# A change to a kernel

A Trainium2 kernel in Tile for eight cores. Each change is traced through the code before it is run; then its result is given, and at the end why.

## The inputs

From the reference program:

~~~python
kernel_name = 'mk_flamingo_gated_d1_seqx_r4_d9c9ec'
~~~

The reference program's inputs, by name, type and shape, before any split over the cores:

~~~text
x: bfloat16 [4, 512, 512]
ctx_1024: bfloat16 [4, 512, 256]
g_xattn: bfloat16 [1]
g_ffn: bfloat16 [1]
L0_xattn_Wq: bfloat16 [128, 256]
L0_xattn_bq: bfloat16 [128]
L0_xattn_Wk: bfloat16 [128, 256]
L0_xattn_bk: bfloat16 [128]
L0_ffn_Wr: bfloat16 [64, 512]
L0_ffn_router_bias: bfloat16 [64]
L0_ffn_affinity: bfloat16 [64, 4]
L0_ffn_te_W1: bfloat16 [256, 512]
L0_ffn_te_b1: bfloat16 [256]
L0_ffn_te_W2: bfloat16 [4, 256]
L0_ffn_te_b2: bfloat16 [4]
L0_ffn_Wg: bfloat16 [64, 512, 128]
L0_ffn_Wu: bfloat16 [64, 512, 128]
L0_ffn_Wd: bfloat16 [64, 128, 512]
L0_ffn_Sg: bfloat16 [2, 512, 512]
L0_ffn_Su: bfloat16 [2, 512, 512]
L0_ffn_Sd: bfloat16 [2, 512, 512]
~~~

## The kernel

This version passes the check below. Lines that stand in the diff are not repeated here, as marked.

~~~python
import numpy as np
import concourse.bass as bass
from concourse import mybir
from concourse.libnrt import (
    PhysicalAddress,
    get_dma_mask_from_physical,
    logical_to_physical_core_id,
)
from concourse.kernels.custom_comms.operand import DstId, remote_transfer
from concourse.masks import make_identity
dt = mybir.dt
BF, FH, F32 = dt.bfloat16, dt.float16, dt.float32
ACT = mybir.ActivationFunctionType
ALU = mybir.AluOpType
AX = mybir.AxisListType
ENG = mybir.EngineType
NT = 4
P = 128
EL = 32
CAP = 24
NG = 8
GE = 4
NX = 4
XPOS = 6
LV = -(-P // CAP) - 1
EDGES = (0, 256, 384, 512)
NQ = len(EDGES) - 1
def input_shard_spec():
    b = ("core_a", "core_b")
    return {
        "x": (b, None, None),
        "ctx_1024": (b, None, None),
        "L0_ffn_Wg": ("hbm", None, None),
        "L0_ffn_Wu": ("hbm", None, None),
        "L0_ffn_Wd": ("hbm", None, None),
        "L0_ffn_Sg": ("hbm", None, None),
        "L0_ffn_Su": ("hbm", None, None),
        "L0_ffn_Sd": ("hbm", None, None),
    }
def kernel(tc, ins, outs):
    nc = tc.nc
    with (
        tc.sbuf_pool(name="keep", bufs=1) as keep,
        tc.psum_pool(name="ps", bufs=1) as ps,
        tc.manual_schedule(engines={ENG.PE, ENG.DVE, ENG.Activation}),
    ):
        body(tc, nc, ins, outs[0], keep, ps)
def body(tc, nc, ins, out, keep, ps):
    I = {k.replace("L0_xattn_", "").replace("L0_ffn_", ""): v for k, v in ins.items()}
    sync, act, pool, dve, pe = nc.sync, nc.scalar, nc.gpsimd, nc.vector, nc.tensor
    mid_cm = tc.sbuf_pool(name="mid", bufs=1)
    mid = mid_cm.__enter__()
    attn_cm = tc.sbuf_pool(name="attn", bufs=1)
    ap = attn_cm.__enter__()
    def PT(shape, dtype, tag):
        return ps.tile(shape, dtype, name=tag, tag=tag, bufs=4 if tag == "acc" else 2)
    def pbc(a, n=P):
        return a.partition_broadcast(n)
    def row(a):
        return a.rearrange("(o n) -> o n", o=1)
    idb = keep.tile([P, P], BF, name="idb")
# ... lines 62 to 79 stand in the diff
    w1_sb = ap.tile([P, 2, 512], BF, name="w1_sb")
    w2_sb = ap.tile([4, 256], BF, name="w2_sb")
    b1_sb = ap.tile([1, 256], BF, name="b1_sb")
    b2_sb = ap.tile([1, 4], BF, name="b2_sb")
    g2 = keep.tile([P, 2], BF, name="g2")
    sync.dma_start(out=g2[:, 0:1], in_=pbc(I["g_xattn"][:]))
    sync.dma_start(out=g2[:, 1:2], in_=pbc(I["g_ffn"][:]))
    sync.dma_start(out=w1_sb[:], in_=I["te_W1"][:, :].rearrange("(c p) d -> p c d", p=P))
    sync.dma_start(out=w2_sb[:], in_=I["te_W2"][:, :])
    sync.dma_start(out=b1_sb[:], in_=row(I["te_b1"][:]))
    sync.dma_start(out=b2_sb[:], in_=row(I["te_b2"][:]))
    mhalf = keep.tile([P, NT], F32, name="mhalf")
    pool.memset(mhalf[:], -0.5)
    h = (pool.partition_id()) % 2
    wr_sb = ap.tile([64, 512], BF, name="wr_sb")
    rb_sb = ap.tile([P, 64], BF, name="rb_sb")
    af_sb = ap.tile([P, 64, 4], BF, name="af_sb")
    for i, off in ((0, h * 32), (1, 32 - h * 32)):
        pool.dma_start(out=wr_sb[i * 32:(i + 1) * 32, :], in_=I["Wr"][bass.ds(off, 32), :])
        pool.dma_start(out=rb_sb[:, i * 32:(i + 1) * 32], in_=pbc(I["router_bias"][bass.ds(off, 32)]))
        pool.dma_start(out=af_sb[:, i * 32:(i + 1) * 32, :], in_=pbc(I["affinity"][bass.ds(off, 32), :]))
    sg_sb = keep.tile([P, 4, 512], BF, name="sg_sb")
    su_sb = keep.tile([P, 4, 512], BF, name="su_sb")
    sd_sb = keep.tile([P, 4, 512], BF, name="sd_sb", tag="sd")
    sync.dma_start(out=sg_sb[:], in_=I["Sg"][0, :, :].rearrange("(p k) f -> p k f", k=4))
    sync.dma_start(out=su_sb[:], in_=I["Su"][0, :, :].rearrange("(p k) f -> p k f", k=4))
    wg_all = keep.tile([P, EL, 4, 128], BF, name="wg_all")
    wu_all = keep.tile([P, EL, 4, 128], BF, name="wu_all")
    wd_all = keep.tile([P, EL, 512], BF, name="wd_all")
    for g in range(NG):
        es = slice(g * GE, (g + 1) * GE)
        sync.dma_start(out=wg_all[:, es], in_=I["Wg"][es, :, :].rearrange("e (p k) f -> p e k f", k=4))
        sync.dma_start(out=wu_all[:, es], in_=I["Wu"][es, :, :].rearrange("e (p k) f -> p e k f", k=4))
        sync.dma_start(out=wd_all[:, es], in_=I["Wd"][es, :, :].rearrange("e f d -> f e d"))
        if g == 0:
            sync.dma_start(out=sd_sb[:], in_=I["Sd"][0, :, :].rearrange("(j p) d -> p j d", p=P))
    ups = keep.tile([P, P], FH, name="ups")
    pool.memset(ups[:], 1.0)
    pool.affine_select(out=ups[:], in_=ups[:], compare_op=ALU.is_gt, fill=0.0, base=0,
                       pattern=[[1, P]], channel_multiplier=-1)
    one1 = keep.tile([P, P], FH, name="one1")
    pool.memset(one1[:], 1.0)
    avg = keep.tile([P, 1], FH, name="avg")
    pool.memset(avg[:], 1.0 / 512)
    ctab = np.zeros((P, 32 + 32 + LV + NX + 40), np.float32)
    ctab[:, :32] = np.where(np.arange(32) < CAP, np.arange(1, 33), -1.0)
    ctab[:, 32:64] = np.arange(32)
    ctab[:, 64:64 + LV] = CAP * np.arange(1, LV + 1)
    ctab[:, 64 + LV:64 + LV + NX] = np.arange(1, NX + 1)
    ctab[:, 64 + LV + NX:] = NX * np.arange(40)
    iota_t = nc.inline_tensor(ctab)
    consts = keep.tile([P, ctab.shape[1]], F32, name="consts")
    pool.dma_start(out=consts[:], in_=iota_t[:, :])
    iota = consts[:, 0:32]
    eidx = consts[:, 32:64]
    lvls = consts[:, 64:64 + LV]
    xidx = consts[:, 64 + LV:64 + LV + NX]
    rnds = consts[:, 64 + LV + NX:]
    flat = keep.tile([P, NT, 512], FH, name="flat")
    flatT = keep.tile([P, 4, 512], FH, name="flatT", tag="fT")
    x1h = keep.tile([P, NT, 512], FH, name="x1h")
    tg = keep.tile([P, 2], F32, name="tg")
    wsel = keep.tile([P, NT, EL], F32, name="wsel")
    pos1 = keep.tile([P, NT, EL], F32, name="pos1")
    cumf = keep.tile([P, LV, EL], F32, name="cumf")
    rbase = keep.tile([P, 1], F32, name="rbase")
    nr_i = keep.tile([1, 1], dt.int32, name="nr_i")
    hsh = keep.tile([P, 4, 512], BF, name="hsh", tag="hsh")
    ctxT = ap.tile([P, 2, 512], BF, name="ctxT")
    wqT = ap.tile([P, 2, P], BF, name="wqT")
    wkT = ap.tile([P, 2, P], BF, name="wkT")
    qT = ap.tile([P, 512], F32, name="qT")
    kT = ap.tile([P, 512], F32, name="kT")
    bqkf = ap.tile([P, 2], F32, name="bqkf")
    pw = PT([P, 4, P], BF, "w")
    for c in range(2):
        pe.transpose(pw[:, c, :], wq_sb[:, c * P:(c + 1) * P], idb[:])
    for c in range(2):
        pe.transpose(pw[:, 2 + c, :], wk_sb[:, c * P:(c + 1) * P], idb[:])
    pcs = []
    for c in range(2):
        pc = PT([P, 4, P], BF, "gu")
        for t in range(NT):
            pe.transpose(pc[:, t, :], ctx_sb[:, t, c * P:(c + 1) * P], idb[:])
        pcs.append(pc)
    act.copy(out=wqT[:], in_=pw[:, 0:2, :])
    dve.tensor_copy(out=wkT[:], in_=pw[:, 2:4, :])
    act.copy(out=ctxT[:, 0, :], in_=pcs[0][:].rearrange("p t f -> p (t f)"))
    dve.tensor_copy(out=ctxT[:, 1, :], in_=pcs[1][:].rearrange("p t f -> p (t f)"))
    dve.tensor_copy(out=bqkf[:], in_=bqk[:])
    pq = PT([P, 512], F32, "w")
    pk = PT([P, 512], F32, "gu")
    for c in range(2):
        pe.matmul(pq[:], lhsT=wqT[:, c, :], rhs=ctxT[:, c, :], start=c == 0, stop=c == 1)
    for c in range(2):
        pe.matmul(pk[:], lhsT=wkT[:, c, :], rhs=ctxT[:, c, :], start=c == 0, stop=c == 1)
    act.activation(out=qT[:], in_=pq[:], func=ACT.Identity, bias=bqkf[:, 0:1])
    dve.tensor_scalar(out=kT[:], in0=pk[:], scalar1=bqkf[:, 1:2], scalar2=None, op0=ALU.add)
    act.activation(out=tg[:], in_=g2[:], func=ACT.Tanh)
    en = []
    for m in range(NT):
        p_ = PT([P, 512], F32, "acc")
        pe.matmul(p_[:], lhsT=qT[:, m * P:(m + 1) * P], rhs=kT[:], start=True, stop=True)
        en.append(p_)
    xln = ap.tile([P, NT, 512], FH, name="xln")
    mv = ap.tile([P, NT, 2], F32, name="mv")
    def ln1_stats(t):
        st = ap.tile([P, 6], F32, name=f"st{t}")
        dve.bn_stats(out=st[:], in_=x_sb[:, t, :])
        dve.bn_aggr(out=mv[:, t, :], in_=st[:])
    rs1_ = ap.tile([P, NT], F32, name="rs1_")
    ve1 = ap.tile([P, NT], F32, name="ve1")
    def ln1_rstd(a, b):
        pool.tensor_scalar(out=ve1[:, a:b], in0=mv[:, a:b, 1], scalar1=1e-5, scalar2=None, op0=ALU.add)
        pool.tensor_tensor(out=rs1_[:, a:b], in0=ve1[:, a:b], in1=mhalf[:, a:b], op=ALU.pow)
    def ln1_apply(t):
        dve.tensor_scalar(out=xln[:, t, :], in0=x_sb[:, t, :], scalar1=mv[:, t, 0:1], scalar2=rs1_[:, t:t + 1],
                          op0=ALU.subtract, op1=ALU.mult)
    attT = ap.tile([P, 4, 512], FH, name="attT")
    xlnT = ap.tile([P, 4, 512], FH, name="xlnT")
    nm = ap.tile([P, NT], F32, name="nm")
    zs = ap.tile([P, NT], F32, name="zs")
    rz = ap.tile([P, NT], F32, name="rz")
    prs, p16s = [], []
    def soft_max(m):
        dve.tensor_reduce(out=nm[:, m:m + 1], in_=en[m][:], axis=AX.X, op=ALU.max, negate=True)
        pr = ap.tile([P, 512], F32, name="pr", tag="pr", bufs=2)
        act.activation(out=pr[:], in_=en[m][:], func=ACT.Exp, bias=nm[:, m:m + 1], accum_out=zs[:, m:m + 1])
        prs.append(pr)
    def soft_scale(m):
        dve.reciprocal(out=rz[:, m:m + 1], in_=zs[:, m:m + 1])
        p16 = ap.tile([P, 512], FH, name="p16", tag="p16", bufs=2)
        dve.tensor_scalar(out=p16[:], in0=prs[m][:], scalar1=rz[:, m:m + 1], scalar2=None, op0=ALU.mult)
        px = PT([P, 4, P], FH, "w")
        for n in range(4):
            pe.transpose(px[:, n, :], p16[:, n * P:(n + 1) * P], idh[:])
        (act.copy if m != 2 else dve.tensor_copy)(out=attT[:, :, m * P:(m + 1) * P], in_=px[:])
    wrT = ap.tile([P, 4, 64], BF, name="wrT")
    w2T = ap.tile([P, 2, 4], BF, name="w2T")
    w1T = ap.tile([P, 4, 2, P], BF, name="w1T")
    def tr_w1(c):
        pw = PT([P, 4, P], BF, "w")
        for k in range(4):
            pe.transpose(pw[:, k, :], w1_sb[:, c, k::4], idb[:])
        act.copy(out=w1T[:, :, c, :], in_=pw[:])
    def tr_wr():
        pw = PT([P, 4, 64], BF, "gu")
        for k in range(4):
            pe.transpose(pw[:, k, :], wr_sb[:, k::4], idb[:64, :64])
        act.copy(out=wrT[:], in_=pw[:])
        pw = PT([P, 2, 4], BF, "gu")
# ... lines 231 to 279 stand in the diff
    def x1_norm(t):
        dve.tensor_scalar(out=flat[:, t, :], in0=x1[:, t, :], scalar1=sx[:, t, 1:2], scalar2=sx[:, t, 3:4],
                          op0=ALU.add, op1=ALU.mult)
        for k in range(4):
            pe.matmul(pmean[:, k:k + 1], lhsT=flat[:, t, k::4], rhs=avg[:], start=t == 0 and k == 0,
                      stop=t == NT - 1 and k == 3, skip_group_check=True)
        px = PT([P, 4, P], FH, "w")
        for k in range(4):
            pe.transpose(px[:, k, :], flat[:, t, k::4], idh[:])
        return px
    def x1_tr(t, px):
        (act.copy if t < 3 else dve.tensor_copy)(out=flatT[:, :, t * P:(t + 1) * P], in_=px[:])
    dve.memset(pmean[:], 0.0)
    x1_sum(0)
# ... lines 294 to 301 stand in the diff
    x1_tr(2, px2)
    px3 = x1_norm(3)
    meanT = ap.tile([P, 4], FH, name="meanT")
    dve.tensor_copy(out=meanT[:], in_=pmean[:])
    ph1 = PT([P, 2], F32, "gu")
    for c in range(2):
        for k in range(4):
            pe.matmul(ph1[:, c:c + 1], lhsT=w1T[:, k, c, :], rhs=meanT[:, k:k + 1], start=k == 0, stop=False)
        pe.matmul(ph1[:, c:c + 1], lhsT=b1_sb[0:1, c * P:(c + 1) * P], rhs=one1[0:1, 0:1], start=False, stop=True)
    h1 = ap.tile([P, 2], FH, name="h1")
    act.activation(out=h1[:], in_=ph1[:], func=ACT.Gelu)
    x1_tr(3, px3)
    afh = ap.tile([P, 64, 4], F32, name="afh")
    pool.tensor_scalar(out=afh[:], in0=af_sb[:], scalar1=0.5, scalar2=None, op0=ALU.mult)
    plg = PT([P, NT, 64], F32, "acc")
    for t in range(NT):
        for k in range(4):
            pe.matmul(plg[:, t, :], lhsT=flatT[:, k, t * P:(t + 1) * P], rhs=wrT[:, k, :], start=k == 0, stop=k == 3)
    ptl = PT([P, 4], F32, "gu")
    for c in range(2):
        pe.matmul(ptl[:], lhsT=h1[:, c:c + 1].to_broadcast([P, P]), rhs=w2T[:, c, :], start=c == 0, stop=False)
    pe.matmul(ptl[:], lhsT=one1[0:1, :], rhs=b2_sb[0:1, :], start=False, stop=True)
    sh_ps = {}
    def shared_mm(j, which, tag):
        w_ = (sg_sb, su_sb)[which]
        p_ = PT([P, 512], F32, tag)
        for k in range(4):
            pe.matmul(p_[:], lhsT=w_[:, k, j * P:(j + 1) * P], rhs=flatT[:, k, :], start=k == 0, stop=k == 3)
        sh_ps[j, which] = p_
    def shared_act(j):
        sl = mid.tile([P, 512], F32, name="sls", tag="sls", bufs=1)
        act.activation(out=sl[:], in_=sh_ps[j, 0][:], func=ACT.Silu)
        dve.scalar_tensor_tensor(out=hsh[:, j, :], in0=sl[:], scalar=tg[:, 1:2], in1=sh_ps[j, 1][:],
                                 op0=ALU.mult, op1=ALU.mult)
    shared_mm(0, 0, "acc")
    shared_mm(0, 1, "acc")
    shared_mm(1, 0, "acc")
    tnm = ap.tile([P, 1], F32, name="tnm")
    dve.tensor_reduce(out=tnm[:], in_=ptl[:], axis=AX.X, op=ALU.max, negate=True)
    te = ap.tile([P, 4], F32, name="te")
    tz = ap.tile([P, 1], F32, name="tz")
# ... lines 343 to 359 stand in the diff
    mloc = mid.tile([P, NT, EL], FH, name="mloc")
# ... lines 361 to 403 stand in the diff
        fl = mid.tile([P, LV, EL], F32, name="fl")
        dve.tensor_tensor(out=fl[:], in0=ce[:].unsqueeze(1).broadcast_to([P, LV, EL]),
                          in1=lvls.unsqueeze(2).broadcast_to([P, LV, EL]), op=ALU.is_gt)
        cu = mid.tile([P, LV, EL], F32, name="cu")
        f2 = fl[:].rearrange("p j e -> p (j e)")
        dve.tensor_tensor_scan(out=cu[:].rearrange("p j e -> p (j e)"), data0=f2, data1=f2, initial=0.0,
                               op0=ALU.add, op1=ALU.max)
        pool.tensor_tensor(out=cumf[:], in0=cu[:], in1=fl[:], op=ALU.mult)
        nrf = mid.tile([P, 40], F32, name="nrf")
        dve.tensor_scalar(out=nrf[:], in0=rnds, scalar1=cu[:, LV - 1, EL - 1:EL], scalar2=None, op0=ALU.is_lt)
        nrs = mid.tile([1, 1], F32, name="nrs")
        dve.tensor_reduce(out=nrs[:], in_=nrf[0:1, :], axis=AX.X, op=ALU.add)
        dve.tensor_copy(out=nr_i[:], in_=nrs[:])
        pool.memset(rbase[:], 0.0)
    attn_cm.__exit__(None, None, None)
    with tc.sbuf_pool(name="moe", bufs=1) as mp:
        rx = [mp.tile([P, 7, NT, EDGES[q + 1] - EDGES[q]], BF, name=f"rx{q}") for q in range(NQ)]
        packs = {}
        def packed(kind, n):
            shape, dtype = ([GE, NT, 32], BF) if kind == "hb" else ([GE, P], FH)
            if n != "f" and n >= 5:
                if kind not in packs:
                    tag = "hsh" if kind == "hb" else "sd"
                    packs[kind] = keep.tile([P, 4] + shape, dtype, name=f"{kind}p", tag=tag)
                    if kind == "hb":
                        pool.memset(packs[kind][:], 0.0)
                return packs[kind][:, n - 5]
            t_ = (mid if n != "f" and n < 2 else mp).tile([P] + shape, dtype, name=f"{kind}{n}")
            if kind == "hb":
                pool.memset(t_[:], 0.0)
            return t_[:]
        def shared_down(t):
            pe.matmul(acc[t][:], lhsT=idh[:], rhs=x1h[:, t, :], start=True, stop=False, skip_group_check=True)
            for j in range(4):
# ... lines 438 to 449 stand in the diff
                for t in range(NT):
                    pe.matmul(px[:, :, t, :], lhsT=flat[:, t, k::4], rhs=self.sel[:, :, t, :CAP],
                              start=True, stop=True)
                (act.copy if k % 2 else dve.tensor_copy)(
                    out=self.XT[:, k].rearrange("p e t s -> p (e t s)"), in_=px[:].rearrange("p e t s -> p (e t s)"))
# ... lines 455 to 467 stand in the diff
                act.activation(out=sl[:], in_=self.pgu[:, 0], func=ACT.Silu)
# ... lines 469 to 484 stand in the diff
                pool.tensor_tensor(
                    out=selw[:], in0=self.sel[:],
                    in1=self.wts.rearrange("p t e -> p e t").unsqueeze(3).broadcast_to([P, GE, NT, 32]),
                    op=ALU.mult)
                pst = PT([P, GE, P], FH, "w")
# ... lines 490 to 507 stand in the diff
            oh = mp.tile([P, NX, LV, EL], FH, name="oh")
            dve.tensor_tensor(out=oh[:], in0=cr[:].unsqueeze(1).broadcast_to([P, NX, LV, EL]),
                              in1=xidx.unsqueeze(2).unsqueeze(3).broadcast_to([P, NX, LV, EL]), op=ALU.is_equal)
            ohe = mp.tile([P, NX, EL], F32, name="ohe")
            dve.tensor_reduce(out=ohe[:], in_=oh[:].rearrange("p x j e -> p x e j"), axis=AX.X, op=ALU.add)
            pool.tensor_tensor(out=oh[:], in0=oh[:],
                               in1=lvls.unsqueeze(1).unsqueeze(3).broadcast_to([P, NX, LV, EL]), op=ALU.mult)
            bx = mp.tile([P, NX], F32, name="bx")
            tmp = mp.tile([P, NX, EL], F32, name="tmpe")
            pool.tensor_tensor(out=tmp[:], in0=ohe[:], in1=eidx.unsqueeze(1).broadcast_to([P, NX, EL]), op=ALU.mult)
            big = mp.tile([P, NT, NX, EL], FH, name="big")
            bigw = mp.tile([P, NT, NX, EL], FH, name="bigw")
            for t in range(NT):
                pool.tensor_tensor(out=big[:, t], in0=ohe[:], in1=pos1[:, t].unsqueeze(1).broadcast_to([P, NX, EL]), op=ALU.mult)
# ... lines 522 to 528 stand in the diff
            exf = mp.tile([1, NX], F32, name="exf")
            dve.tensor_reduce(out=exf[:], in_=tmp[0:1], axis=AX.X, op=ALU.add)
            dve.tensor_copy(out=ex[:], in_=exf[:])
            px_ = mp.tile([P, NT, NX], F32, name="posx")
            wx_ = mp.tile([P, NT, NX], F32, name="wx")
# ... lines 534 to 620 stand in the diff
                first = arm.logical - rank
                def phys(lg_):
                    return logical_to_physical_core_id(lg_ % 128, arm.node_id_4, trn_type="TRN2")
                root = phys(first)
                pa = PhysicalAddress.from_phys(root)
                if rank:
                    cc.remote_dma_fused([remote_transfer(
                        dst_ids=[DstId(rid=pa.rid, pnc=pa.pnc)],
                        dma_engine_mask=get_dma_mask_from_physical(arm.pa.phys, root),
                        remote_sem=cc.sems[q].sem,
                        src=pb[q].rearrange("p t d -> p (t d)"),
                        dst=rx[q][:, rank - 1].rearrange("p t d -> p (t d)"))])
                else:
# ... lines 634 to 674 stand in the diff
~~~

## The check

Each version is built for the chip and then run in the instruction-level simulator with its race detector on. The run must end, and the outputs must be finite and agree with the reference within bounds. A version can fail by a data race, a semaphore race, a deadlock, NaN or inf, wrong values, a read of memory that it has not written, or a refusal by the build. The simulator fills memory that was never written with NaN and refuses most reads of bytes that still belong to an earlier tile. Tile gives a tile its slot at its first write; tiles of one tag take their slots in the order in which the code first writes them, while other ready work may be reordered; a deadlock over slots is found when the kernel is built.

## Change 1, to the kernel above

~~~diff
--- before.py
+++ after.py
@@ -62,18 +62,26 @@
     make_identity(nc, idb[:])
     idh = keep.tile([P, P], FH, name="idh")
     make_identity(nc, idh[:])
-    warm = keep.tile([P, 1], F32, name="warm")
-    dve.memset(warm[:], 0.0)
-    act.activation(out=warm[:], in_=warm[:], func=ACT.Exp)
     ctx_sb = ap.tile([P, NT, 256], BF, name="ctx_sb")
     wq_sb = ap.tile([P, 256], BF, name="wq_sb")
     wk_sb = ap.tile([P, 256], BF, name="wk_sb")
     x_sb = ap.tile([P, NT, 512], BF, name="x_sb")
-    sync.dma_start(out=wq_sb[:], in_=I["Wq"][:, :])
-    sync.dma_start(out=ctx_sb[:], in_=I["ctx_1024"][0, :, :].rearrange("(t p) c -> p t c", p=P))
+    act.dma_start(out=wq_sb[:], in_=I["Wq"][:, :])
     act.dma_start(out=wk_sb[:], in_=I["Wk"][:, :])
     for t in range(0, NT, 2):
+        sync.dma_start(out=ctx_sb[:, t:t + 2], in_=I["ctx_1024"][0, t * P:t * P + 256, :].rearrange("(t p) c -> p t c", p=P))
+    for t in range(0, NT, 2):
         sync.dma_start(out=x_sb[:, t:t + 2], in_=I["x"][0, t * P:t * P + 256, :].rearrange("(t p) c -> p t c", p=P))
+    warm = keep.tile([P, 1], F32, name="warm")
+    dve.memset(warm[:], 0.0)
+    act.activation(out=warm[:], in_=warm[:], func=ACT.Exp)
+    zero = ap.tile([P, 512], BF, name="zero")
+    dve.memset(zero[:], 0.0)
+    def keep_warm(n, tag="acc"):
+        pz = PT([P, 512], F32, tag)
+        for _ in range(n):
+            pe.matmul(pz[:], lhsT=zero[:, :P], rhs=zero[:], start=True, stop=True)
+    keep_warm(5)
     bqk = ap.tile([P, 2], BF, name="bqk")
     act.dma_start(out=bqk[:, 0:1], in_=I["bq"][:].rearrange("(p o) -> p o", o=1))
     act.dma_start(out=bqk[:, 1:2], in_=I["bk"][:].rearrange("(p o) -> p o", o=1))
@@ -231,49 +239,53 @@
         for c in range(2):
             pe.transpose(pw[:, c, :], w2_sb[:, c * P:(c + 1) * P], idb[:4, :4])
         act.copy(out=w2T[:], in_=pw[:])
-    ln1_stats(0)
-    ln1_stats(1)
-    ln1_rstd(0, 2)
-    ln1_stats(2)
-    soft_max(0)
-    ln1_stats(3)
-    ln1_rstd(2, 4)
-    soft_max(1)
-    tr_w1(0)
-    ln1_apply(0)
-    ln1_apply(1)
-    soft_scale(0)
-    soft_max(2)
-    tr_w1(1)
-    ln1_apply(2)
-    ln1_apply(3)
-    soft_scale(1)
-    soft_max(3)
-    tr_wr()
-    act.activation(out=warm[:], in_=warm[:], func=ACT.Gelu)
-    for k in range(4):
+    def xln_tr(k, eng):
         px = PT([P, 4, P], FH, "gu")
         for t in range(NT):
             pe.transpose(px[:, t, :], xln[:, t, k * P:(k + 1) * P], idh[:])
-        (act.copy if k % 2 else dve.tensor_copy)(out=xlnT[:, k, :], in_=px[:].rearrange("p t f -> p (t f)"))
-        if k == 1:
-            soft_scale(2)
+        eng(out=xlnT[:, k, :], in_=px[:].rearrange("p t f -> p (t f)"))
+    ln1_stats(0)
+    tr_w1(0)
+    ln1_stats(1)
+    ln1_rstd(0, 2)
+    soft_max(0)
+    tr_w1(1)
+    ln1_stats(2)
+    soft_max(1)
+    tr_wr()
+    soft_scale(0)
+    ln1_stats(3)
+    ln1_rstd(2, 4)
+    soft_max(2)
+    soft_scale(1)
+    ln1_apply(0)
+    ln1_apply(1)
+    soft_max(3)
+    ln1_apply(2)
+    ln1_apply(3)
+    xln_tr(0, dve.tensor_copy)
+    xln_tr(1, act.copy)
+    soft_scale(2)
+    xln_tr(2, dve.tensor_copy)
+    xln_tr(3, act.copy)
+    xm = [PT([P, 512], F32, "acc") for _ in range(NT)]
+    for t in range(NT):
+        for n in range(4):
+            pe.matmul(xm[t][:, :256], lhsT=xlnT[:, n, t * P:(t + 1) * P], rhs=attT[:, n, :256], start=n == 0, stop=n == 3)
     soft_scale(3)
+    act.activation(out=warm[:], in_=warm[:], func=ACT.Gelu)
     x1 = ap.tile([P, NT, 512], F32, name="x1")
     sx = ap.tile([P, NT, 4], F32, name="sx")
     pmean = PT([P, 4], F32, "gu")
-    xm = []
     for t in range(NT):
-        pm = PT([P, 512], F32, "acc")
         for n in range(4):
-            pe.matmul(pm[:], lhsT=xlnT[:, n, t * P:(t + 1) * P], rhs=attT[:, n, :], start=n == 0, stop=n == 3)
-        xm.append(pm)
+            pe.matmul(xm[t][:, 256:], lhsT=xlnT[:, n, t * P:(t + 1) * P], rhs=attT[:, n, 256:], start=n == 0, stop=n == 3)
     def x1_sum(t):
         pm = xm[t]
         dve.scalar_tensor_tensor(out=x1[:, t, :], in0=pm[:], scalar=tg[:, 0:1], in1=x_sb[:, t, :],
                                  op0=ALU.mult, op1=ALU.add, accum_out=sx[:, t, 0:1])
         dve.tensor_scalar(out=sx[:, t, 1:2], in0=sx[:, t, 0:1], scalar1=-1.0 / 512, scalar2=None, op0=ALU.mult)
-        sq = ap.tile([P, 512], F32, name="sq", tag="sq", bufs=2)
+        sq = ap.tile([P, 512], F32, name="sq", tag="sq", bufs=1)
         act.activation(out=sq[:], in_=x1[:, t, :], func=ACT.Square, bias=sx[:, t, 1:2], accum_out=sx[:, t, 2:3])
         pool.tensor_scalar(out=sx[:, t, 2:3], in0=sx[:, t, 2:3], scalar1=1.0 / 512, scalar2=1e-5, op0=ALU.mult, op1=ALU.add)
         pool.tensor_tensor(out=sx[:, t, 3:4], in0=sx[:, t, 2:3], in1=mhalf[:, 0:1], op=ALU.pow)
@@ -294,8 +306,8 @@
     x1_sum(1)
     x1_sum(2)
     px0 = x1_norm(0)
+    x1_sum(3)
     x1_tr(0, px0)
-    x1_sum(3)
     px1 = x1_norm(1)
     x1_tr(1, px1)
     px2 = x1_norm(2)
@@ -343,17 +355,20 @@
     act.activation(out=te[:], in_=ptl[:], func=ACT.Exp, bias=tnm[:], accum_out=tz[:])
     for t in range(NT):
         act.mul(out=x1h[:, t, :], in_=x1[:, t, :], mul=0.5)
+    rbf = mid.tile([P, 64], F32, name="rbf")
+    pool.tensor_copy(out=rbf[:], in_=rb_sb[:])
     dom = mid.tile([P, 64], F32, name="dom")
-    dve.tensor_scalar(out=dom[:], in0=afh[:, :, 0], scalar1=te[:, 0:1], scalar2=None, op0=ALU.mult)
-    for q in range(1, 4):
-        dve.scalar_tensor_tensor(out=dom[:], in0=afh[:, :, q], scalar=te[:, q:q + 1], in1=dom[:],
-                                 op0=ALU.mult, op1=ALU.add)
+    domt = mid.tile([P, 64, 4], F32, name="domt")
+    dve.tensor_tensor(out=domt[:], in0=afh[:], in1=te[:].unsqueeze(1).broadcast_to([P, 64, 4]), op=ALU.mult)
     trz = mid.tile([P, 1], F32, name="trz")
     dve.reciprocal(out=trz[:], in_=tz[:])
+    dve.tensor_reduce(out=dom[:], in_=domt[:], axis=AX.X, op=ALU.add)
     domb = ap.tile([P, 64], F32, name="domb")
     dve.scalar_tensor_tensor(out=domb[:], in0=dom[:], scalar=trz[:], in1=rb_sb[:], op0=ALU.mult, op1=ALU.add)
     se = mid.tile([P, NT, 64], F32, name="se")
     dve.tensor_tensor(out=se[:], in0=plg[:], in1=domb[:].unsqueeze(1).broadcast_to([P, NT, 64]), op=ALU.add)
+    lg = mid.tile([P, NT, 64], F32, name="lg")
+    pool.tensor_tensor(out=lg[:], in0=se[:], in1=rbf[:].unsqueeze(1).broadcast_to([P, NT, 64]), op=ALU.subtract)
     t8 = mid.tile([P, NT, 8], F32, name="t8")
     for t in range(NT):
         dve.max(out=t8[:, t, :], in_=se[:, t, :])
@@ -361,43 +376,39 @@
     dve.tensor_tensor(out=mloc[:], in0=se[:, :, :EL], in1=t8[:, :, 3:4].broadcast_to([P, NT, EL]), op=ALU.is_ge)
     ppos = PT([P, NT, EL], F32, "gu")
     pe.matmul(ppos[:], lhsT=ups[:], rhs=mloc[:], start=True, stop=True)
+    lmx = mid.tile([P, NT], F32, name="lmx")
+    dve.tensor_reduce(out=lmx[:], in_=lg[:], axis=AX.X, op=ALU.max, negate=True)
+    mk = mid.tile([P, NT, 64], FH, name="mk")
+    dve.tensor_tensor(out=mk[:], in0=se[:], in1=t8[:, :, 3:4].broadcast_to([P, NT, 64]), op=ALU.is_ge)
     dve.scalar_tensor_tensor(out=pos1[:], in0=ppos[:], scalar=1.0, in1=mloc[:], op0=ALU.add, op1=ALU.mult)
-    def make_sel(pos, pool_):
-        s = pool_.tile([P, GE, NT, 32], FH, name="sel", tag="sel", bufs=2)
-        dve.tensor_tensor(
+    def make_sel(pos, eng):
+        s = keep.tile([P, GE, NT, 32], FH, name="sel", tag="sel", bufs=3)
+        eng.tensor_tensor(
             out=s[:],
             in0=pos.rearrange("p t e -> p e t").unsqueeze(3).broadcast_to([P, GE, NT, 32]),
             in1=iota.unsqueeze(1).unsqueeze(1).broadcast_to([P, GE, NT, 32]),
             op=ALU.is_equal)
         return s
-    sel0 = make_sel(pos1[:, :, 0:GE], keep)
+    sel0 = make_sel(pos1[:, :, 0:GE], dve)
     pcnt = PT([P, NT, EL], F32, "gu")
     pe.matmul(pcnt[:], lhsT=one1[:], rhs=mloc[:], start=True, stop=True)
-    lg = mid.tile([P, NT, 64], F32, name="lg")
-    lmx = mid.tile([P, NT], F32, name="lmx")
     ee = mid.tile([P, NT, 64], F32, name="ee")
     s2 = mid.tile([P, NT], F32, name="s2")
-    mk = mid.tile([P, NT, 64], FH, name="mk")
     em = mid.tile([P, NT, 64], F32, name="em")
     s1 = mid.tile([P, NT], F32, name="s1")
     rs1 = mid.tile([P, NT], F32, name="rs1")
     ce = mid.tile([P, EL], F32, name="ce")
     def w_logits():
-        dve.tensor_scalar(out=dom[:], in0=dom[:], scalar1=trz[:], scalar2=None, op0=ALU.mult)
-        dve.tensor_tensor(out=lg[:], in0=plg[:], in1=dom[:].unsqueeze(1).broadcast_to([P, NT, 64]), op=ALU.add)
-        dve.tensor_reduce(out=lmx[:], in_=lg[:], axis=AX.X, op=ALU.max, negate=True)
         for t in range(NT):
             act.activation(out=ee[:, t, :], in_=lg[:, t, :], func=ACT.Exp, bias=lmx[:, t:t + 1],
                            accum_out=s2[:, t:t + 1])
-        act.activation(out=warm[:], in_=warm[:], func=ACT.Silu)
+        pool.tensor_tensor(out=em[:], in0=ee[:], in1=mk[:], op=ALU.mult)
     def w_weights():
-        dve.tensor_tensor(out=mk[:], in0=se[:], in1=t8[:, :, 3:4].broadcast_to([P, NT, 64]), op=ALU.is_ge)
-        dve.tensor_tensor(out=em[:], in0=ee[:], in1=mk[:], op=ALU.mult)
         dve.tensor_reduce(out=s1[:], in_=em[:], axis=AX.X, op=ALU.add)
         dve.scalar_tensor_tensor(out=s1[:], in0=s2[:], scalar=1e-8, in1=s1[:], op0=ALU.mult, op1=ALU.add)
         dve.reciprocal(out=rs1[:], in_=s1[:])
         dve.tensor_scalar(out=rs1[:], in0=rs1[:], scalar1=tg[:, 1:2], scalar2=None, op0=ALU.mult)
-        dve.tensor_tensor(out=wsel[:], in0=em[:, :, :EL], in1=rs1[:].unsqueeze(2).broadcast_to([P, NT, EL]), op=ALU.mult)
+        pool.tensor_tensor(out=wsel[:], in0=em[:, :, :EL], in1=rs1[:].unsqueeze(2).broadcast_to([P, NT, EL]), op=ALU.mult)
     def x_count():
         dve.tensor_reduce(out=ce[:], in_=pcnt[:].rearrange("p t e -> p e t"), axis=AX.X, op=ALU.max)
     def x_list():
@@ -438,12 +449,12 @@
                 pe.matmul(acc[t][:], lhsT=hsh[:, j, t * P:(t + 1) * P], rhs=sd_sb[:, j, :],
                           start=False, stop=False, skip_group_check=True)
         class Group:
-            def __init__(self, n, pos, wts, weights, sel=None):
+            def __init__(self, n, pos, wts, weights, sel=None, eng=None):
                 self.hb = packed("hb", n)
                 self.ST = packed("ST", n)
                 self.weights = weights
                 self.wts = wts
-                self.sel = sel if sel is not None else make_sel(pos, keep)
+                self.sel = sel if sel is not None else make_sel(pos, eng or dve)
                 self.XT = mid.tile([P, 4, GE, NT, CAP], FH, name="XT", tag="XT", bufs=2)
             def gather(self, k):
                 px = PT([P, GE, NT, CAP], F32, "w")
@@ -455,13 +466,12 @@
             def gu_start(self, gi):
                 self.gi = gi
                 self.pgu = PT([P, 2, 2, NT * CAP], F32, "gu")
-            def gu_mm(self, i):
+            def gu_mm(self, i, q):
                 e = self.gi * 2 + i
-                wg, wu, _ = self.weights(e)
-                for q, w_ in ((0, wg), (1, wu)):
-                    for k in range(4):
-                        pe.matmul(self.pgu[:, q, i], lhsT=w_[:, k, :],
-                                  rhs=self.XT[:, k, e].rearrange("p t s -> p (t s)"), start=k == 0, stop=k == 3)
+                w_ = self.weights(e)[q]
+                for k in range(4):
+                    pe.matmul(self.pgu[:, q, i], lhsT=w_[:, k, :],
+                              rhs=self.XT[:, k, e].rearrange("p t s -> p (t s)"), start=k == 0, stop=k == 3)
             def gu_act(self):
                 gi = self.gi
                 sl = mid.tile([P, 2, NT * CAP], F32, name="sl", tag="sl", bufs=2)
@@ -469,16 +479,15 @@
                 dve.tensor_tensor(out=self.hb[:, 2 * gi:2 * gi + 2, :, :CAP],
                                   in0=sl[:].rearrange("p e (t s) -> p e t s", t=NT),
                                   in1=self.pgu[:, 1].rearrange("p e (t s) -> p e t s", t=NT), op=ALU.mult)
-            def y_start(self, q):
-                self.q, self.w = q, EDGES[q + 1] - EDGES[q]
-                self.Y = mp.tile([P, GE, self.w], BF, name="Y", tag="Y", bufs=4, padded_shape=[P, GE, 256])
+            def y_start(self, lo, hi):
+                self.lo, self.hi, self.w = lo, hi, hi - lo
+                self.Y = mp.tile([P, GE, self.w], BF, name="Y", tag="Y", bufs=6)
             def y(self, e0, tag="w", eng=0):
                 n = 512 // self.w
-                lo, hi = EDGES[self.q], EDGES[self.q + 1]
                 py = PT([P, n, self.w], F32, tag)
                 for i in range(n):
                     pe.matmul(py[:, i], lhsT=self.hb[:, e0 + i].rearrange("p t s -> p (t s)"),
-                              rhs=self.weights(e0 + i)[2][:, lo:hi], start=True, stop=True)
+                              rhs=self.weights(e0 + i)[2][:, self.lo:self.hi], start=True, stop=True)
                 (act.copy if eng else dve.tensor_copy)(out=self.Y[:, e0:e0 + n, :], in_=py[:])
             def st(self):
                 selw = mid.tile([P, GE, NT, 32], FH, name="selw", tag="selw", bufs=2)
@@ -490,18 +499,17 @@
                 for e in range(GE):
                     pe.transpose(pst[:, e, :], selw[:, e].rearrange("p t s -> p (t s)"), idh[:])
                 act.copy(out=self.ST, in_=pst[:])
-            def combine(self, last=False):
-                lo, hi = EDGES[self.q], EDGES[self.q + 1]
+            def combine(self, lo, hi, last=False):
                 for e in range(GE):
                     for t in range(NT):
                         r = slice(t * 32, t * 32 + 32)
-                        pe.matmul(acc[t][:, lo:hi], lhsT=self.ST[r, e, :], rhs=self.Y[r, e, :],
+                        pe.matmul(acc[t][:, lo:hi], lhsT=self.ST[r, e, :], rhs=self.Y[r, e, lo - self.lo:hi - self.lo],
                                   start=False, stop=last and e == GE - 1,
                                   tile_position=(t * 32, 0), skip_group_check=True)
-        def base_group(g, sel=None):
+        def base_group(g, sel=None, eng=None):
             es = slice(g * GE, g * GE + GE)
             return Group(g, pos1[:, :, es], wsel[:, :, es],
-                         lambda e: (wg_all[:, g * GE + e], wu_all[:, g * GE + e], wd_all[:, g * GE + e, :]), sel)
+                         lambda e: (wg_all[:, g * GE + e], wu_all[:, g * GE + e], wd_all[:, g * GE + e, :]), sel, eng)
         def extra_list():
             cr = mp.tile([P, LV, EL], F32, name="cr")
             pool.tensor_scalar(out=cr[:], in0=cumf[:], scalar1=rbase[:], scalar2=None, op0=ALU.subtract)
@@ -522,7 +530,7 @@
                 pool.tensor_tensor(out=bigw[:, t], in0=ohe[:], in1=wsel[:, t].unsqueeze(1).broadcast_to([P, NX, EL]), op=ALU.mult)
             pool.tensor_scalar(out=rbase[:], in0=rbase[:], scalar1=float(NX), scalar2=None, op0=ALU.add)
             return oh, bx, tmp, big, bigw
-        def extra_group(n, lst):
+        def extra_prep(lst):
             oh, bx, tmp, big, bigw = lst
             dve.tensor_reduce(out=bx[:], in_=oh[:].rearrange("p x j e -> p x (j e)"), axis=AX.X, op=ALU.add)
             ex = mp.tile([1, NX], dt.int32, name="ex")
@@ -534,87 +542,99 @@
             dve.tensor_reduce(out=px_[:], in_=big[:], axis=AX.X, op=ALU.add)
             dve.tensor_reduce(out=wx_[:], in_=bigw[:], axis=AX.X, op=ALU.add)
             dve.tensor_tensor(out=px_[:], in0=px_[:], in1=bx[:].unsqueeze(1).broadcast_to([P, NT, NX]), op=ALU.subtract)
+            return px_, wx_, ex
+        def extra_group(n, prep):
+            px_, wx_, ex = prep
             regs = [nc.values_load(ex[0:1, i:i + 1], engines=[ENG.PE], min_val=0, max_val=EL - 1) for i in range(NX)]
             def weights(e):
                 d = bass.ds(regs[e], 1)
                 return (wg_all[:, d].rearrange("p o k f -> p (o k) f"), wu_all[:, d].rearrange("p o k f -> p (o k) f"),
                         wd_all[:, d, :].rearrange("p o d -> p (o d)"))
             return Group(n, px_[:], wx_[:], weights)
-        def steps(g, nxt, prv):
+        def steps(g, nxt, prv, st=True):
             if prv is not None:
-                prv.y_start(0)
+                prv.y_start(0, EDGES[1])
             for gi in range(2):
                 g.gu_start(gi)
-                g.gu_mm(0)
+                g.gu_mm(0, 0)
                 if nxt is not None:
                     nxt.gather(2 * gi)
-                g.gu_mm(1)
-                g.gu_act()
+                g.gu_mm(0, 1)
+                if prv is not None:
+                    prv.y(2 * gi, eng=gi)
+                g.gu_mm(1, 0)
                 if nxt is not None:
                     nxt.gather(2 * gi + 1)
-                if prv is not None:
-                    prv.y(2 * gi, eng=gi)
-            g.st()
+                g.gu_mm(1, 1)
+                g.gu_act()
+            if st:
+                g.st()
         order = list(range(XPOS)) + ["x"] + list(range(XPOS, NG))
         groups = [base_group(0, sel0)]
+        w_logits()
         groups[0].gather(0)
         groups[0].gather(1)
-        w_logits()
         groups[0].gather(2)
         groups[0].gather(3)
+        groups.append(base_group(1, eng=dve))
+        act.activation(out=warm[:], in_=warm[:], func=ACT.Silu)
         shared_mm(1, 1, "acc")
-        groups.append(base_group(1))
+        steps(groups[0], groups[1], None, st=False)
+        w_weights()
         shared_act(0)
-        w_weights()
         shared_act(1)
         shared_mm(2, 0, "acc")
         shared_mm(2, 1, "acc")
-        steps(groups[0], groups[1], None)
+        x_count()
+        groups[0].st()
         shared_act(2)
-        x_count()
         shared_mm(3, 0, "acc")
         shared_mm(3, 1, "acc")
         x_list()
         shared_act(3)
         lst = extra_list()
         acc = [PT([P, 512], F32, "acc") for _ in range(NT)]
-        for t in range(NT):
-            shared_down(t)
         done = []
+        clear = [(q, r) for q in range(NQ) for r in range(7)]
         for n in range(1, NG + 1):
+            if n == 2:
+                prep = extra_prep(lst)
+            if n == 3:
+                nr = nc.values_load(nr_i[0:1, 0:1], min_val=0, max_val=40)
             if n + 1 <= NG:
                 o = order[n + 1]
-                nxt = extra_group(NG, lst) if o == "x" else base_group(o)
+                nxt = extra_group(NG, prep) if o == "x" else base_group(o)
                 groups.append(nxt)
             else:
                 nxt = None
-            if 2 <= n < 2 + NQ:
-                pool.memset(rx[n - 2][:], 0.0)
+            if n > 2:
+                for q, r in clear[:4]:
+                    pool.memset(rx[q][:, r], 0.0)
+                clear = clear[4:]
             prv = groups[n - 1]
             steps(groups[n], nxt, prv)
-            if prv is not None:
-                done.append(prv)
-            if len(done) == 2:
-                for d in done:
-                    d.combine()
-                done = []
+            if n == 1:
+                for t in range(NT):
+                    shared_down(t)
+            done.append(prv)
+            if len(done) == 3:
+                for d in done[:2]:
+                    d.combine(0, EDGES[1])
+                done = done[2:]
+        assert not clear
         last = groups[-1]
-        last.y_start(0)
+        last.y_start(0, EDGES[1])
         last.y(0, "w", 0)
         last.y(2, "w", 1)
-        nr = nc.values_load(nr_i[0:1, 0:1], min_val=0, max_val=40)
         with tc.If(nr > 1, preferred_fallthrough_block=False):
             with tc.For_i(1, nr):
-                fallback(extra_list, extra_group, steps)
-        done.append(last)
-        for d in done:
-            d.combine(last=d is last)
+                fallback(extra_list, extra_prep, extra_group, steps)
         pball = keep.tile([P, NT * 512], BF, name="pball", tag="fT")
         pb = [pball[:, NT * EDGES[q]:NT * EDGES[q + 1]].rearrange("p (t d) -> p t d", t=NT) for q in range(NQ)]
-        def evac_piece(q):
+        def evac_piece(q, both=True):
             lo, hi = EDGES[q], EDGES[q + 1]
             for t in range(NT):
-                (act.copy if t % 2 else dve.tensor_copy)(out=pb[q][:, t, :], in_=acc[t][:, lo:hi])
+                (act.copy if t % 2 or not both else dve.tensor_copy)(out=pb[q][:, t, :], in_=acc[t][:, lo:hi])
         def send_piece(cc, q):
             for arm in tc.SwitchCoreId([ENG.Pool], n=256):
                 rank = arm.logical % 8
@@ -634,41 +654,44 @@
                     n = sum(bin(get_dma_mask_from_physical(phys(first + r), root)).count("1") for r in range(1, 8))
                     cc.wait_entry_barrier(synchronizes=[rx[q][:]])
                     cc.wait_inc(cc.sems[q], n, acquire=[rx[q][:]])
-        def finish_piece(q):
+        def finish_piece(q, engs=(sync,)):
             lo, hi = EDGES[q], EDGES[q + 1]
             for b in range(4):
                 a0 = pb[q] if b == 0 else rx[q][:, 2 * b - 1]
                 dst = rx[q][:, 2 * b]
                 dve.tensor_tensor(out=dst, in0=a0, in1=rx[q][:, 2 * b], op=ALU.add)
-                sync.dma_start(out=out[b, :, lo:hi].rearrange("(t p) d -> p t d", p=P), in_=dst)
+                engs[b % len(engs)].dma_start(out=out[b, :, lo:hi].rearrange("(t p) d -> p t d", p=P), in_=dst)
+        def y_rest(gs):
+            for i, g in enumerate(gs):
+                g.y_start(EDGES[1], 512)
+                for j in range(2):
+                    g.y(2 * j, ("w", "gu")[i % 2], j)
+        done.append(last)
         with tc.collective(replica_groups=[list(range(8))], shared_outs=[r[:] for r in rx], sems=NQ) as cc:
+            for d in done:
+                d.combine(0, EDGES[1], last=d is last)
             evac_piece(0)
             send_piece(cc, 0)
+            y_rest(groups[:5])
+            for g in groups[:5]:
+                g.combine(EDGES[1], 512)
+            y_rest(groups[5:])
+            finish_piece(0)
             for q in range(1, NQ):
-                todo = []
-                for i, g in enumerate(groups):
-                    g.y_start(q)
-                    for j, e0 in enumerate(range(0, GE, 512 // g.w)):
-                        g.y(e0, ("w", "gu")[i % 2], (i + j) % 2)
-                    todo.append(g)
-                    if len(todo) == 3:
-                        todo.pop(0).combine()
-                for g in todo:
-                    g.combine(last=g is groups[-1])
-                evac_piece(q)
+                for g in groups[5:]:
+                    g.combine(EDGES[q], EDGES[q + 1], last=g is last)
+                evac_piece(q, False)
                 send_piece(cc, q)
-                if q > 1:
-                    finish_piece(q - 2)
-            for q in range(max(NQ - 2, 0), NQ):
-                finish_piece(q)
+            finish_piece(1)
+            finish_piece(2, (sync, act))
     mid_cm.__exit__(None, None, None)
-def fallback(extra_list, extra_group, steps):
-    xg = extra_group("f", extra_list())
+def fallback(extra_list, extra_prep, extra_group, steps):
+    xg = extra_group("f", extra_prep(extra_list()))
     for k in range(4):
         xg.gather(k)
     steps(xg, None, None)
-    for q in range(NQ):
-        xg.y_start(q)
-        for e0 in range(0, GE, 512 // xg.w):
+    for lo, hi in ((0, 256), (256, 512)):
+        xg.y_start(lo, hi)
+        for e0 in (0, 2):
             xg.y(e0)
-        xg.combine()
+        xg.combine(lo, hi)
~~~

### Trace

1. Hunks in order.
 - Loads: `wq_sb` moves to the ACT queue, and ctx is split into two DMAs. `warm` moves down. `zero` (ap) and `keep_warm(5)` (one "acc" bank) are new.
 - Attention: the `soft_max`, `soft_scale`, `ln1_*` and `tr_*` calls are reordered and `xln_tr` is added. `xm` becomes four "acc" tiles filled in column halves. `sq` goes from 2 buffers to 1.
 - `x1_sum(3)` moves ahead of `x1_tr(0, px0)`.
 - Router: `rbf` and `domt` are new. `lg` is now `se - rbf` on Pool. `mk` and `lmx` come earlier, and `em` and `wsel` move to Pool. Tag "sel" gets 3 buffers in keep.
 - Group: `gu_mm` is split by q, Y spans `lo:hi` with 6 buffers, and `combine` takes columns.
 - Extra group: split into prep and group.
 - Main loop: `st` of group 0 is delayed, `shared_down` moves to n=1, combines lag by up to three groups, rx is cleared in pieces, and `nr` is loaded at n=3.
 - Tail: three pieces become one half plus two quarters, with combines inside the collective. `fallback` takes two halves.

2. Loads. For t=0 and t=2, `ctx_sb[:, t:t + 2]` receives rows 0:256 and 256:512, so all four blocks are written before the transposes. `dve.memset(zero[:], 0.0)` precedes the warm matmuls, whose output of 512 fp32 is one bank. `PT` is defined above. Nothing reads `pz`, so the slot frees after the last matmul. "acc" has 4 slots: pz, en0, en1, en2, with en3 taking the slot of pz. Closed.

3. Attention order: is a slot held past its reuse? Tag "pr" has 2. `soft_max(0)` and `(1)` fill it; `soft_scale(0)` reads pr0 before `soft_max(2)`, and `soft_scale(1)` reads pr1 before `soft_max(3)`. "p16" is read at once by its transposes. "gu" and "w" tiles in `tr_*` and `xln_tr` are copied out immediately. All four `ln1_apply` calls precede `xln_tr(0, ...)`, and `ln1_rstd(2, 4)` precedes `ln1_apply(2)`. Every early read has its writer.

4. `xm` in halves. `rhs=attT[:, n, :256]` needs query blocks m=0,1, written by `soft_scale(0)` and `(1)`. The second half needs m=2,3, both written before it. Does `start` on columns 256: damage the first half? The Trainium skill's PSUM page says `first_mm` clears bits over the bank but not data. The first half had its n=3 matmul already and never accumulates again, so its values stand. Each en tile was last read in `soft_max`, all of them before `xm[0]`.

5. Router arithmetic. `domt` is afh times te over [P,64,4], and the reduce over q gives the old sum. `domb` = dom·trz + bias, and `se` = plg + domb. `lg` = se − bias equals the old plg + dom·trz up to fp32 rounding. Pool's new operations here read only SBUF (rb_sb, se, rbf, ee, mk, em, rs1), so the PSUM ban is respected. `rbf` is written from `rb_sb` before `lg`; `mk` and `lmx` precede `w_logits`. The read of plg that followed the attn exit has gone, and no deferred function touches an ap tile.

6. "acc" slots around the shared expert: plg, (0,0), (0,1), (1,0) fill four. (1,1) takes the slot of plg, whose last reader is now `se`. (2,0) and (2,1) follow `shared_act(0)`; (3,0) and (3,1) follow `shared_act(1)` and `(2)`; `acc` is first written at n=1, after `shared_act(3)`. Closed.

7. "gu" during `steps(groups[0], ...)`: pcnt stays live until `x_count()`, which comes after steps. Does the second `pgu` deadlock? One slot holds pcnt; the first `pgu` takes the other and `gu_act` reads it out before gi=1 needs a slot. Tile allocates from a free pool, so the second `pgu` takes that slot. The demand is two.

8. Group 0 weights. `steps(..., st=False)` comes before `w_weights()`, and `groups[0].st()` comes after it, so `wsel` is written before `selw`. "sel" holds sel0 and sel1 then; sel2 comes after sel0 is last read. XT has 2: XT2 is written at n=1, after group 0's gate and up matmuls. The `gu_mm` calls write four disjoint regions of `pgu`, each closing before the next starts; q and i cover 0..1 both.

9. Main loop by hand. done: n=1 [g0], n=2 [g0,g1], n=3 combines g0,g1 and keeps g2; n=5 combines g2,g3; n=7 combines g4,g5; n=8 leaves [g6,g7], and last is added later. At most 3 Y are live, or 5 inside `fallback` with its two halves, out of 6. `shared_down` at n=1 opens acc before the first combine at n=3. `packs` reuse hsh and sd at n=4, after their last readers at n=1.

10. Clears: 21 pieces, four for each of n=3..8, which is 24 places. `assert not clear` holds, and every rx piece is written before the collective and before `finish_piece` reads it. `prep` exists at n=2, and n=5 uses it. `nr_i` is written in `x_list()`, before n=3.

11. Space, per partition, with small tiles rounded to 32 bytes.
 - keep: 98304 expert weights + 28672 (seven 4 KiB tiles) + 1024 (four 256-byte tiles) + 704 (small tiles and consts) + 1664 (wsel, pos1, cumf) + 3072 (sel) = 133440.
 - mid: 24160, including XT 6144, sls 2048, hb and ST 4096, selw 2048, sl 1536.
 - attn: 53280, with `sq` at 2048.
 - mp: rx 28672 + Y 12288 + hb and ST 8192 + extra lists 5216 = 54368.

 The peak is 133440 + 24160 + 54368 = 211968. The Trainium skill's SBUF page gives about 208 KiB, 212992. It fits by about 1 KiB; the exact cap and padding are the builder's.

12. Tail. `combine(0, EDGES[1], ...)` of g6, g7 and last precedes `y_rest`, which replaces `self.Y`. `y_rest(groups[:5])` needs 5 slots, and its combines come before the 4 of `groups[5:]`. Slices: q=1 reads Y 0:128 and q=2 reads 128:256, with `self.lo` = 256. Columns 256:512 therefore get all nine groups once: five in one call, four in quarters.

13. `evac_piece` reads a bank that PE writes next. Tile serialises pairs of two engines on one bank within a tensor, which covers the collision. Row tile t writes only acc[t] in `combine`, so two row tiles never share a bank.

14. Does `finish_piece(0)` on DVE before `send_piece(cc, 1)` form a cycle between cores? The root's DVE waits for seven q=0 sends, which follow each sender's own `evac_piece(0)`; nothing there needs the root's later pieces. `evac_piece(q, False)` runs on ACT, so it is not behind that wait. The reads of `rx[q]` are tied by `acquire=[rx[q][:]]`. The final ACT DMA of `dst` follows its DVE write as a tracked dependency.

15. Weighing. No fault was found. The riskiest new access is the Y demand in the tail, closed by the combines of `groups[:5]` before `y_rest(groups[5:])`; the narrowest margin is SBUF, about 1 KiB. The forecast is a pass, with a refusal for space as the main remaining risk.

Verdict before the run: it passes the check (chance of passing: 80 in 100).

### Result

The version passed the check.

## Why change 1 passed

A near version read memory that it had not written, or went out of bounds:

~~~text
concourse.bass_interp.WorkerFailure: Worker process crashed during simulation: 1 (exit code 1), 2 (exit code 1), 3 (exit code 1), 4 (exit code 1), 5 (exit code 1), 6 (exit code 1), 7 (exit code 1), 8 (exit code 1)
Worker 1 raised RuntimeError: Attempt to read data for sbuf tensor wsel_213 (id: 38) accessed memory that's uninitialized
(The other workers' errors are in this exception's `raised`, and on stderr.)
~~~

From that version to this one:

~~~diff
--- before.py
+++ after.py
@@ -552,5 +552,5 @@
                         wd_all[:, d, :].rearrange("p o d -> p (o d)"))
             return Group(n, px_[:], wx_[:], weights)
-        def steps(g, nxt, prv):
+        def steps(g, nxt, prv, st=True):
             if prv is not None:
                 prv.y_start(0, EDGES[1])
@@ -568,5 +568,6 @@
                 g.gu_mm(1, 1)
                 g.gu_act()
-            g.st()
+            if st:
+                g.st()
         order = list(range(XPOS)) + ["x"] + list(range(XPOS, NG))
         groups = [base_group(0, sel0)]
@@ -579,5 +580,5 @@
         act.activation(out=warm[:], in_=warm[:], func=ACT.Silu)
         shared_mm(1, 1, "acc")
-        steps(groups[0], groups[1], None)
+        steps(groups[0], groups[1], None, st=False)
         w_weights()
         shared_act(0)
@@ -586,4 +587,5 @@
         shared_mm(2, 1, "acc")
         x_count()
+        groups[0].st()
         shared_act(2)
         shared_mm(3, 0, "acc")
~~~

The easiest place to break is the first group's weights. `st()` builds `selw` from `self.wts`, a view of `wsel`, and only `w_weights()` writes `wsel`. Before the change, `w_weights()` came ahead of `steps(groups[0], groups[1], None)`, whose unconditional `g.st()` therefore read finished weights. The change moves the call to `steps` in front of `w_weights()`. Two printed items keep that right: `st=False` skips `st()` inside `steps`, and `groups[0].st()` stands after `w_weights()` and `x_count()`. Nothing inside that call needs `wsel`: the gathers use `sel`, and the gate and up products use `XT` and expert weights. The first Y and combine of group 0 come later, after its `ST` exists.

The near version kept `g.st()` in that early call. All that differs is the `st` argument, the guard, `st=False` and the later `groups[0].st()`. Its message names an uninitialized read of `wsel_213`; in the moved `st()` the only read of `wsel` is the Pool multiply into `selw`, through `self.wts`.

The rule comes from the code and the message: dependencies follow program order, so a read traced before its only writer has no write to wait for. Queue timing cannot repair that.

On a chip. No chip run of this version is shown, and a pass in the simulator leaves that open.

The trace in hindsight. The forecast was right. Step 8 decided it: it placed `w_weights()` before `groups[0].st()`, the very order the near version lacked.

Step 1 is false where it says "three pieces become one half plus two quarters": `EDGES = (0, 256, 384, 512)` is unchanged, so the pieces were already 256, 128 and 128 columns; the Y spans and the schedule changed.

Recounting confirms step 11: 133440 + 24160 + 54368 = 211968 bytes, about 850 below about 212,800, with attention at 53280. The 21 clears in 24 places and the three live Y tiles also hold.

Step 11 left the builder's cap open; the build fitting settles that doubt. Step 7 leaned on the free-pool allocation of slots; the build shows no deadlock there.

To carry over. When a helper is called earlier to overlap work, list each tensor it reads and check that its writer still comes first in program order; split off the part whose input is not ready, as `st()` is here.
